# A change to a kernel

A Trainium2 kernel in raw Bass. Each change is traced through the code before it is run; then its result is given, and at the end why.

## The inputs

The reference program's inputs, by name, type and shape:

~~~text
L0_attn_a_x: float32 [1, 2048, 128]
L0_attn_a_Wq: float32 [128, 128]
L0_attn_a_bq: float32 [128]
L0_attn_a_Wk: float32 [128, 128]
L0_attn_a_bk: float32 [128]
L0_attn_a_Wv: float32 [128, 128]
L0_attn_a_bv: float32 [128]
L0_attn_a_Wo: float32 [128, 128]
L0_attn_a_bo: float32 [128]
L0_attn_a_projection: float32 [16, 32, 8]
L0_attn_b_Wq: float32 [128, 128]
L0_attn_b_bq: float32 [128]
L0_attn_b_Wk: float32 [128, 128]
L0_attn_b_bk: float32 [128]
L0_attn_b_Wv: float32 [128, 128]
L0_attn_b_bv: float32 [128]
L0_attn_b_Wo: float32 [128, 128]
L0_attn_b_bo: float32 [128]
L0_attn_b_g: float32 [16]
L0_attn_b_Wg1: float32 [64, 128]
L0_attn_b_bg1: float32 [64]
L0_attn_b_Wg2: float32 [16, 64]
L0_attn_b_bg2: float32 [16]
L0_ffn_prototypes: float32 [32, 128]
L0_ffn_B: float32 [32, 16, 128]
L0_ffn_A: float32 [32, 128, 16]
L0_ffn_bias: float32 [32, 128]
L0_ffn_temp: float32 []
L1_attn_a_w_attn: float32 [128, 384]
L1_attn_a_w_proj: float32 [128, 128]
L1_attn_b_Wq: float32 [128, 128]
L1_attn_b_bq: float32 [128]
L1_attn_b_Wk: float32 [128, 128]
L1_attn_b_bk: float32 [128]
L1_attn_b_Wv: float32 [128, 128]
L1_attn_b_bv: float32 [128]
L1_attn_b_Wr: float32 [128, 512]
L1_attn_b_br: float32 [512]
L1_attn_b_Wo: float32 [128, 128]
L1_attn_b_bo: float32 [128]
L1_ffn_Wg: float32 [128, 8]
L1_ffn_W1: float32 [8, 128, 256]
L1_ffn_W2: float32 [8, 256, 128]
~~~

## The kernel

This version passes the check below. Parts that the changes do not touch are left out, as marked.

~~~python
from contextlib import ExitStack
import concourse.bass as bass
from concourse import mybir
ALU = mybir.AluOpType
ACT = mybir.ActivationFunctionType
AX = mybir.AxisListType.X
F32 = mybir.dt.float32
F16 = mybir.dt.float16
I32 = mybir.dt.int32
U32 = mybir.dt.uint32
P = 128
T = 2048
D = 128
NT = T // P
TPC = 4
NC = NT // TPC
NFR = NC + 1
CT = TPC * P
H = 16
DH = D // H
NF = 32
# ... lines 22 to 30 left out
HG = 4
VW = DH + 1
# ... lines 33 to 37 left out
class Steps:
    def __init__(self, eng, sem):
        self.eng, self.sem = eng, sem
        self.base, self.n, self.reg, self.per = 0, 0, None, 0
    def done(self, ins):
        self.mark(ins)
        self.wait()
    def mark(self, ins):
        ins.then_inc(self.sem, 1)
        self.n += 1
    def wait(self):
        v = self.base + self.n
        self.eng.wait_ge(self.sem, v if self.reg is None else self.reg * self.per + v)
    def enter(self, reg, per):
        self.reg, self.per, self.base, self.n = reg, per, self.base + self.n, 0
    def leave(self, times):
        assert self.n == self.per, (self.n, self.per)
        self.base, self.n, self.reg = self.base + self.per * times, 0, None
def hybrid_kernel(nc, A, out, n_sub=8):
    ctx = ExitStack()
    with ctx:
        def sb(name, shape, dt=F32):
            return ctx.enter_context(nc.sbuf_tensor(name, shape, dt))
        def sem(name):
            return ctx.enter_context(nc.semaphore(name))
        banks = ctx.enter_context(nc.psum_tensor("banks", [P, 8, 512], F32))
        ps = [banks[:, i, :] for i in range(8)]
        X = sb("X", [P, NT + TPC, D])
# ... lines 66 to 72 left out
        ident = sb("ident", [P, P])
        ident16 = sb("ident16", [P, P], F16)
        ones = sb("ones", [P, P])
        xn = sb("xn", [P, TPC, D])
        xnT = sb("xnT", [P, CT])
        BIG = sb("BIG", [P, 2 * H * T], F16)
        W4K = sb("W4K", [P, 8, 512])
        big32 = BIG[:, :].bitcast(F32)
        def big_words(kib, *shape):
            size = 1
            for x in shape:
                size *= x
            flat = big32[:, int(kib * 256):int(kib * 256) + size]
            names = "abcd"[:len(shape)]
            return flat.rearrange("p (" + " ".join(names) + ") -> p " + " ".join(names), **dict(zip(names[1:], shape[1:])))
        a_wqkv = sb("a_wqkv", [P, 3 * D])
        a_wo = sb("a_wo", [P, D])
        a_proj = sb("a_proj", [P, H * NF])
        a_bqkv = sb("a_bqkv", [P, 3 * D])
        a_bo = sb("a_bo", [P, D])
# ... lines 93 to 99 left out
        b_wo = sb("b_wo", [P, D])
# ... lines 101 to 103 left out
        b_wg2 = big_words(62.5, D)[0:HID, :]
        b_gcol = sb("b_gcol", [P, 2])
        c_wqkv, c_wo = b_wqkv, b_wo
        r_wqkv, r_bqkv, r_wr, r_wo, r_bo = a_wqkv, a_bqkv, a_proj, a_wo, a_bo
        r_br = W4K[:, 5, :]
        m_wg = sb("m_wg", [P, E])
        qk = W4K[:, 0:2, :]
        qk_sq = W4K[:, 2:4, :]
        qkT = W4K[:, 4:6, :]
# ... lines 113 to 121 left out
        RQ = BIG[:, 0:H * T].rearrange("p (h t) -> p h t", h=H)
        RK = BIG[:, H * T:2 * H * T].rearrange("p (h t) -> p h t", h=H)
        vgrp = W4K[:, 0:4, :].rearrange("p a (t h w) -> p (a t) h w", h=HG, w=32)
        osb = W4K[:, 4, :]
        oden = sb("oden", [P, HG * 4])
        OT = sb("OT", [P, 17, 4, HG * DH])
        gsum = sb("gsum", [HID, NC])
        gmean = sb("gmean", [HID, 1])
        gexp = sb("gexp", [P, 2])
        gneg = sb("gneg", [P, 1])
        otm = OT[:, 0:16, :, :].rearrange("p s b w -> p s (b w)")
        phq = W4K[:, 0:4, :].rearrange("p a (t d) -> p (a t) d", d=D)
        phk = W4K[:, 4:8, :].rearrange("p a (t d) -> p (a t) d", d=D)
        cz = big_words(40, 2, CT)
        ce = big_words(44, 2, CT)
        causal = sb("causal", [P, P])
        blockm = sb("blockm", [P, H, VW])
        tq = big_words(48, D)
        tk = big_words(48.5, D)
# ... lines 141 to 147 stand in the diff
        hid = W4K[:, 0:4, :].rearrange("p (a f) t -> p a f t", a=2)
        xacc = xn
        logit = big_words(24, NT, E)
        prob = big_words(24.5, NT, E)
        ra = big_words(25.0, NT, E)
        rb = big_words(25.5, NT, E)
        rc = big_words(26.0, NT, E)
        gt = big_words(26.5, NT, E)
        tie = big_words(27.0, NT, E)
        gate = big_words(27.5, NT, E)
# ... lines 158 to 167 left out
        rr = W4K[:, 2, :]
        mx = W4K[:, 3, 0:H * NT + 1]
        mcopy = stk.rearrange("p (b k q) -> p b k q", b=4, k=4)
        m16 = W4K[:, 6, 0:P].bitcast(F16)
        n2 = sb("n2", [P, 2 * TPC * H])
        nrm = sb("nrm", [P, 2 * TPC * H])
        vaug = sb("vaug", [P, NT, H, VW])
        kvacc = big_words(49, 4, HG * VW)
        kvblk = big_words(50, 4, HG * VW)
        feat_k = big32[:, 0:TPC * 512].rearrange("p (t f) -> p t f", t=TPC)
# ... lines 178 to 184 stand in the diff
        x2 = sb("x2", [P, TPC])
        u2 = big_words(2, TPC, NP)
        nd2 = big_words(2.5, TPC, NP)
# ... lines 188 to 195 left out
        wa = big_words(3, TPC, NP)
        wb = big_words(3.5, TPC, NP)
        hw = W4K[:, 0:4, :]
        hwT = W4K[:, 4:8, :]
        u_sq = W4K[:, 0, :].rearrange("p (t d) -> p t d", t=TPC)
        wgt = big_words(4, TPC, NP)
        wgtT = big32[0:NP, 0:CT]
# ... lines 203 to 225 left out
        att_psum = sem("att_psum")
        att_ready = sem("att_ready")
# ... lines 228 to 233 stand in the diff
        top_ready = sem("top_ready")
        dist_ready = sem("dist_ready")
# ... lines 236 to 241 left out
        y_psum = sem("y_psum")
# ... lines 243 to 264 left out
        oT_taken = sem("oT_taken")
# ... lines 266 to 274 left out
        cstate_ready = sem("cstate_ready")
# ... lines 276 to 308 left out
        def rep(ap, n):
            return ap.unsqueeze(1).broadcast_to([ap.shape[0], n, *ap.shape[1:]])
        FFN0 = (1, 3)
        @block.sync
        def _(sp):
            sp.dma_start(X[:, 0:NT, :], A["x"].rearrange("(t p) d -> p t d", p=P)).then_inc(x_in, 16)
            sp.dma_start(a_wqkv[:, :], A["a_wqkv"]).then_inc(wa_in, 16)
            sp.dma_start(a_bqkv[:, :], A["a_bqkv"].partition_broadcast(P)).then_inc(wa_in, 16)
            sp.dma_start(a_bo[:, :], A["a_bo"].partition_broadcast(P)).then_inc(wa_in, 16)
            sp.dma_start(a_wo[:, :], A["a_wo"]).then_inc(wa_in, 16)
            sp.wait_ge(consts, 1)
            for h in range(H):
                sp.dma_start(a_proj[h * DH:(h + 1) * DH, h * NF:(h + 1) * NF], A["a_proj"][h]).then_inc(wa_in, 16)
# ... lines 322 to 337 left out
            def spread_queries(n):
                sp.wait_ge(qz_clear, 1)
                with sp.Fori(0, NC) as c:
                    sp.wait_ge(kq_ready, c * 4 + (16 * n + 4))
                    for j in range(HG):
                        rows = slice(32 * j, 32 * j + 32)
                        sp.dma_start(Qz[rows, j:H:HG, bass.ds(c * CT, CT)],
                                     KQ[rows, :, 0, bass.ds(c * CT, CT)]).then_inc(qz_ready, 16)
# ... lines 346 to 353 left out
            if n_sub > 4:
                sp.wait_ge(var_ready, 4)
                sp.dma_start(c_wqkv[:, :], A["c_wqkv"]).then_inc(wc_in, 16)
                sp.dma_start(c_wo[:, :], A["c_wo"]).then_inc(wc_in, 16)
# ... lines 358 to 370 left out
            sp.dma_start(out.rearrange("(t p) d -> p t d", p=P), X[:, 0:NT, :]).then_inc(stored, 16)
# ... lines 372 to 380 left out
        def _(pool):
            pool.memset(a_proj[:, :], 0.0).then_inc(consts, 1)
            pool.memset(ident[:, :], 0.0).then_inc(pool_step, 1)
# ... lines 384 to 389 left out
            pool.memset(vaug[:, :, :, :], 1.0).then_inc(consts, 1)
# ... lines 391 to 395 left out
            for m in (causal, below, blockm):
                pool.memset(m[:, :] if m is not blockm else m[:, :, :], 1.0).then_inc(pool_step, 1)
# ... lines 398 to 402 left out
            pool.affine_select(out=blockm[:, :, :], in_=blockm[:, :, :], compare_op=ALU.is_ge, fill=0.0, base=0,
                               pattern=[[-DH, H], [0, VW]], channel_multiplier=1).then_inc(pool_step, 1)
            pool.wait_ge(pool_step, 6)
            pool.affine_select(out=blockm[:, :, :], in_=blockm[:, :, :], compare_op=ALU.is_ge, fill=0.0, base=DH - 1,
                               pattern=[[DH, H], [0, VW]], channel_multiplier=-1).then_inc(consts, 1)
            pool.memset(Qz.bitcast(F32), 0.0).then_inc(qz_clear, 1)
            def group_values(n):
# ... lines 410 to 412 left out
                with pool.Fori(0, HG) as g:
                    pool.wait_ge(pv_done, g * (NC * NT) + (HG * NC * NT * n + 2))
                    pool.tensor_copy(vgrp[:, :, :, 0:VW], vaug[:, :, bass.ds(g * HG, HG), :]).then_inc(vgrp_ready, 1)
# ... lines 416 to 418 left out
            if n_sub > 4:
                with pool.Fori(0, NT) as t:
# ... lines 421 to 423 left out
                    pool.tensor_copy(tq[:, :], phq[:, bass.ds(t, 1), :].rearrange("p a d -> p (a d)")).then_inc(staged, 1)
                    pool.tensor_copy(tk[:, :], phk[:, bass.ds(t, 1), :].rearrange("p a d -> p (a d)")).then_inc(staged, 1)
            pool.sem_inc(xall_ready, 1)
            def keep_tokens(s, n):
                with pool.Fori(0, NC) as c:
                    pool.wait_ge(xT_ready, c + (NFR * s + 1))
                    pool.tensor_copy(xall[:, bass.ds(c * CT, CT)], xnT[:, :]).then_inc(xall_ready, 1)
# ... lines 431 to 440 left out
        def _(pe):
            def front(s, c):
                pe.wait_ge(xn_ready, c + (NFR * s + 1))
                for t in range(TPC):
                    mm = pe.transpose(ps[0][:, t * P:(t + 1) * P], xn[:, t, :], ident[:, :])
                mm.then_inc(xT_psum, 1)
            def transposed(s, c):
# ... lines 448 to 463 stand in the diff
                for t in range(TPC):
                    for j in range(3):
                        mm = pe.matmul(ps[2 + j][:, t * P:(t + 1) * P], xnT[:, t * P:(t + 1) * P],
# ... lines 467 to 480 left out
            def attend(n, keys, queries):
# ... lines 482 to 488 left out
                def chunk(g, qc, more):
                    i = g * NC + qc
                    for kt in range(NT):
# ... lines 492 to 510 left out
                        if kt in (2, 3, 4, 5):
                            b = kt - 2
                            if b == 0:
                                pe.wait_ge(oT_taken, i + ((HG * NC + 1) * n + 1))
# ... lines 515 to 524 left out
                pe.wait_ge(oT_taken, (HG * NC + 1) * n + HG * NC + 1)
# ... lines 526 to 530 left out
            with pe.Fori(0, NC) as c:
# ... lines 532 to 550 left out
                for f in range(4):
                    for t in range(TPC):
                        mm = pe.matmul(ps[7][:, f * HG * VW:(f + 1) * HG * VW], feat_k[:, t, f * P:(f + 1) * P],
# ... lines 554 to 557 left out
            for c in range(NC):
                for t in range(TPC):
                    for f in range(4):
                        mm = pe.matmul(ps[2][:, f * HG * VW:(f + 1) * HG * VW] if t == 0 else
                                       ps[2 + t][:, f * HG * VW:(f + 1) * HG * VW],
# ... lines 563 to 570 stand in the diff
                    transposed(s, c)
                    for t in range(TPC):
                        mm = pe.matmul(ps[1][:, t * NP:(t + 1) * NP], xnT[:, t * P:(t + 1) * P], f_proto[:, :],
                                       start=True, stop=True)
                    mm.then_inc(xp_psum, 1)
                    for t in range(TPC):
                        mm = pe.matmul(ps[2 + t][:, :], xnT[:, t * P:(t + 1) * P], f_B[:, :], start=True, stop=True)
                    mm.then_inc(h_psum, 1)
                    front(s, c + 1)
                    for t in range(TPC):
# ... lines 581 to 583 left out
                        for f in range(4):
                            mm = pe.transpose(ps[6 + t % 2][:, f * P:(f + 1) * P], hw[:, t, f * P:(f + 1) * P], ident[:, :])
                        mm.then_inc(hwT_psum, 1)
                    transposed(s, c + 1)
                    for t in range(TPC):
                        mm = pe.transpose(ps[0][0:NP, t * P:(t + 1) * P], wgt[:, t, :], ident[:, :])
# ... lines 590 to 598 left out
                    mm.then_inc(y_psum, 1)
# ... lines 600 to 603 left out
            if n_sub > 2:
                pe.wait_ge(wb_in, WB_IN)
                front(2, 0)
                with pe.Fori(0, NC) as c:
                    transposed(2, c)
                    pe.matmul(ps[7][0:HID, :], b_wg1[:, :], xnT[:, :], start=True, stop=True).then_inc(gate_psum, 1)
# ... lines 610 to 615 left out
                pe.wait_ge(qz_ready, 16 * HG * NC)
                pe.wait_ge(os_clear, 2)
# ... lines 618 to 626 stand in the diff
            pe.sem_inc(cadd_psum, 1)
            if n_sub > 4:
                pe.wait_ge(wc_in, WC_IN)
                front(4, 0)
                with pe.Fori(0, NC) as c:
                    transposed(4, c)
                    project_qkv(c_wqkv)
                    front(4, c + 1)
# ... lines 635 to 648 stand in the diff
                    pe.matmul(ps[6][:, 0:H * VW], tk, v_here.rearrange("p h v -> p (h v)"), start=True,
                              stop=True).then_inc(cadd_psum, 1)
                    pe.wait_ge(tqT_ready, t + 1)
# ... lines 652 to 663 stand in the diff
                    transposed(s, c)
                    pe.wait_ge(logit_ready, c + (NC * n + 1))
                    for t in range(TPC):
                        mm = pe.matmul(ps[1][:, t * E:(t + 1) * E], xnT[:, t * P:(t + 1) * P], m_wg[:, :], start=True, stop=True)
# ... lines 668 to 705 left out
            if n_sub > 6:
                pe.wait_ge(wr_in, WR_IN)
                def rotary(c, t):
                    pe.wait_ge(r_taken, c * TPC + (t + 1))
                    pe.matmul(ps[5 + t % 2], xnT[:, t * P:(t + 1) * P], r_wr[:, :], start=True, stop=True).then_inc(r_psum, 1)
# ... lines 711 to 730 left out
                with pe.Fori(0, H) as h:
                    with pe.Fori(0, NT // 2) as tp:
                        for b in range(2):
                            pe.wait_ge(mcopy_ready, h * NT + tp * 2 + (b + 1))
                            for k in (1, 2, 3, 0):
                                if k == 0:
                                    pe.wait_ge(mfold_ready, h * NT + tp * 2 + (b + 1))
                                mm = pe.matmul(ps[4 * b + k], RQ[:, bass.ds(h, 1), bass.ds(tp * (2 * P) + b * P, P)].rearrange("p a t -> p (a t)"),
                                               RK[:, bass.ds(h, 1), k * CT:(k + 1) * CT].rearrange("p a t -> p (a t)"), start=True, stop=True)
# ... lines 740 to 743 left out
                for a in range(2):
                    mm = pe.transpose(ps[5][:, a * P:(a + 1) * P], mx[:, a * P + 1:(a + 1) * P + 1], ident[:, :])
                mm.then_inc(mT_psum, 1)
                pe.wait_ge(mrow_ready, 32)
# ... lines 748 to 756 stand in the diff
        def _(act):
            def stats(s):
                act.wait_ge(var_ready, s + 1)
                act.activation(std[:, :], var[:, :], ACT.Sqrt).then_inc(std_ready, 1)
# ... lines 761 to 769 stand in the diff
                act.wait_ge(qk_norm2, c + 1)
                act.activation(nrm[:, :], n2[:, :], ACT.Sqrt).then_inc(qk_norm, 1)
                act.wait_ge(qkT_psum, c + 1)
# ... lines 773 to 780 stand in the diff
                with act.Fori(0, NC) as c:
                    act.wait_ge(top_ready, c + (NC * k + 1))
# ... lines 783 to 786 left out
                    for t in range(TPC):
                        act.wait_ge(hwT_psum, c * (TPC + 1) + ((NC * (TPC + 1)) * k + t + 1))
                        act.activation(hwT[:, t, :], ps[6 + t % 2][:, :], ACT.Copy).then_inc(hwT_ready, 1)
                    act.wait_ge(hwT_psum, c * (TPC + 1) + ((NC * (TPC + 1)) * k + TPC + 1))
                    act.activation(wgtT[:, :], ps[0][0:NP, :], ACT.Copy).then_inc(wgtT_ready, 1)
            proto_layer(1, 0)
            def take_cos(n, c):
                for g in range(HG):
                    act.wait_ge(stackT_psum, c * HG + (NC * HG * n + g + 1))
                    act.activation(KQ[:, g, :, bass.ds(c * CT, CT)],
                                   ps[5 + g % 2].bitcast(F16).rearrange("p (a t) -> p a t", a=2), ACT.Copy).then_inc(kq_ready, 1)
            def attend(n, scale):
                with act.Fori(0, HG) as g:
                    for qc in range(NC):
                        i = g * NC + qc
                        for kt in range(NT):
                            act.wait_ge(pv_done, i * NT + (NT * HG * NC * n + kt + 1))
                            for half in range(2):
                                u = 2 * kt + half
# ... lines 806 to 814 stand in the diff
                front(2, 0)
                with act.Fori(0, NC) as c:
                    act.wait_ge(gate_psum, c + 1)
                    act.activation(cz[0:HID, 0, :], ps[7][0:HID, :], ACT.Gelu, bias=b_bg1[:, 0:1],
                                   accum_out=gsum[:, bass.ds(c, 1)]).then_inc(gate_taken, 1)
# ... lines 820 to 823 left out
                act.wait_ge(glogit_psum, 1)
                act.wait_ge(gneg_ready, 1)
# ... lines 826 to 832 stand in the diff
                stats(4)
                front(4, 0)
# ... lines 835 to 837 left out
                    front(4, c + 1)
                    take_cos(1, c)
# ... lines 840 to 846 stand in the diff
                with act.Fori(0, NC) as c:
                    act.wait_ge(xall_ready, c + (NC * n + 2))
# ... lines 849 to 851 left out
                with act.Fori(0, NC) as c:
                    for e in range(E):
                        act.wait_ge(hid_psum, c * E + (NC * E * n + e + 1))
                        act.wait_ge(ye_psum, c * E + (NC * E * n + e + 1))
                        act.activation(hid[:, e % 2, :, :], banks[:, 2 + 2 * (e % 2):4 + 2 * (e % 2), :], ACT.Gelu).then_inc(hid_ready, 1)
# ... lines 857 to 861 left out
            if n_sub > 6:
                stats(6)
                front(6, 0)
                with act.Fori(0, NC) as c:
                    for t in range(TPC):
                        if t == TPC - 2:
                            front(6, c + 1)
                        for v in range(4):
                            act.wait_ge(rT_psum, c * (4 * TPC) + (4 * t + v + 1 + 8))
                            act.activation((RQ, RK)[v // 2][:, 8 * (v % 2):8 * (v % 2) + 8, bass.ds(c * CT + t * P, P)],
                                           ps[(1, 7)[v % 2]].bitcast(F16).rearrange("p (h t) -> p h t", h=8), ACT.Copy).then_inc(rT_act, 1)
                with act.Fori(0, H * NT // 4) as i:
                    for b in range(4):
                        act.wait_ge(mscore_psum, i * 4 + (b + 1))
                        act.wait_ge(max_ready, i * 4 + (b + 1))
# ... lines 877 to 883 stand in the diff
        def _(dve):
            steps = Steps(dve, dve_step)
            def stats(s):
                for t in range(NT):
                    ins = dve.bn_stats(stat6[:, t, :], X[:, t, :])
                steps.done(ins)
                half = 1.0 / 2
                dve.tensor_tensor(tmpa[:, :], stat6[:, :, 1], stat6[:, :, 4], ALU.add).then_inc(dve_step, 1)
                dve.tensor_tensor(tmpb[:, :], stat6[:, :, 1], stat6[:, :, 4], ALU.subtract).then_inc(dve_step, 1)
                dve.tensor_tensor(var[:, :], stat6[:, :, 2], stat6[:, :, 5], ALU.add).then_inc(dve_step, 1)
                steps.n += 3
                steps.wait()
                dve.tensor_scalar(mean[:, 0:NT], tmpa[:, :], half, None, ALU.mult).then_inc(dve_step, 1)
                dve.scalar_tensor_tensor(tmpb[:, :], tmpb[:, :], 0.25, tmpb[:, :], ALU.mult, ALU.mult).then_inc(dve_step, 1)
                dve.tensor_scalar(var[:, :], var[:, :], 1.0 / D, LN_EPS, ALU.mult, ALU.add).then_inc(dve_step, 1)
                steps.n += 3
                steps.wait()
                dve.tensor_tensor(var[:, :], var[:, :], tmpb[:, :], ALU.add).then_inc(var_ready, 1)
                dve.wait_ge(std_ready, s + 1)
                steps.done(dve.reciprocal(rstd[:, 0:NT], std[:, :]))
            def front(s, c):
                if not isinstance(c, int) or s > 0:
                    dve.wait_ge(xT_psum, c + NFR * s)
                for t in range(TPC):
                    ins = dve.tensor_scalar(xn[:, t, :], X[:, bass.ds(c * TPC + t, 1), :].rearrange("p a d -> p (a d)"),
                                            mean_at(c, t), rstd_at(c, t), ALU.subtract, ALU.mult)
                ins.then_inc(xn_ready, 1)
# ... lines 911 to 918 left out
            def x_chunk(c):
                return X[:, bass.ds(c * TPC, TPC), :]
            def b4(ap):
                return ap.rearrange("p (t d) -> p t d", t=TPC)
# ... lines 923 to 930 left out
            def take_qkv(n, c, bias, v):
# ... lines 932 to 936 left out
                steps.wait()
            def head_norms(n, c, op, guard):
                steps.done(dve.tensor_tensor(qk_sq, qk, qk, ALU.mult))
                dve.tensor_reduce(n2[:, :], qk_sq.rearrange("p a (g d) -> p (a g) d", d=DH), AX, ALU.add).then_inc(qk_norm2, 1)
# ... lines 941 to 945 left out
            def stack_cos(q, k, scale):
                halves = cos_q.rearrange("p g (r d) -> p g r d", d=DH), cos_k.rearrange("p g (r d) -> p g r d", d=DH)
                for a, src in enumerate((q, k)):
                    high = halves[a][:, :, 0:2, :] if a == 0 else halves[a][:, :, 0:3:2, :]
                    low = halves[a][:, :, 2 - a, :]
                    src = src.rearrange("p (g d) -> p g d", d=DH)
                    steps.done(dve.tensor_scalar(high, src.unsqueeze(2).broadcast_to([P, TPC * H, 2, DH]), scale, None, ALU.mult))
                    ins = dve.scalar_tensor_tensor(low, src, scale, halves[a][:, :, 0, :], ALU.mult, ALU.subtract)
                    if a == 0:
                        steps.mark(ins)
                ins.then_inc(stack_ready, 1)
            front(0, 0)
            with dve.Fori(0, NC) as c:
                steps.enter(c, 6)
                take_qkv(0, c, a_bqkv, att_v)
                head_norms(0, c, ALU.add, 1e-8).then_inc(qkn_ready, 1)
                front(0, c + 1)
                for r in range(8):
                    dve.wait_ge(feat_psum, c * 8 + (r + 1))
                    dst = feat_k[:, r, :] if r < 4 else feat_q[:, r - 4, bass.ds(c * CT, CT)]
                    dve.tensor_scalar(dst, ps[2 + r % 3][:, :], 0.0, 0.1, ALU.max, ALU.add).then_inc(feat_done, 1)
                dve.wait_ge(kv_psum, c + 1)
                kv = kvacc[:, :, :].rearrange("p f v -> p (f v)")
                dve.tensor_tensor(kv, ps[7][:, 0:4 * HG * VW], kv, ALU.add).then_inc(chunk_done, 1)
                dve.wait_ge(chunk_done, c + 1)
            steps.leave(NC)
            front_left(0)
            for j in range(HG):
                ins = dve.tensor_copy(kvblk[j * NF:(j + 1) * NF, :, j * VW:(j + 1) * VW], kvacc[j * NF:(j + 1) * NF, :, j * VW:(j + 1) * VW])
# ... lines 975 to 985 stand in the diff
                    o = ps[2 + t][:, 0:4 * HG * VW].rearrange("p (h v) -> p h v", v=VW)
                    steps.mark(dve.tensor_scalar(den[:, t, :], o[:, :, DH], 1e-6, None, ALU.max))
                steps.wait()
# ... lines 989 to 998 stand in the diff
            steps.mark(dve.tensor_copy(p2b[:, :], ps[7][:, 0:NP]))
            steps.done(dve.tensor_scalar(invt[:, :], f_temp[:, :], -1.0, None, ALU.mult))
# ... lines 1001 to 1003 left out
            def proto_layer(s, k):
                stats(s)
                front(s, 0)
                with dve.Fori(0, NC) as c:
                    steps.enter(c, 19)
                    dve.wait_ge(xn_ready, c + (NFR * s + 1))
                    xsq = u_sq
                    steps.done(dve.tensor_tensor(xsq, xn[:, :, :], xn[:, :, :], ALU.mult))
                    steps.done(dve.tensor_reduce(x2[:, :], xsq, AX, ALU.add))
                    steps.done(dve.tensor_tensor(u2[:, :, :], rep(p2b[:, :], TPC), col(x2[:, :], NP), ALU.add))
# ... lines 1014 to 1020 left out
                    steps.wait()
                    carry()
                    for t in range(TPC):
                        steps.mark(dve.max_index(idx8[:, t, :], top8[:, t, :], nd2[:, t, :]))
                    steps.wait()
# ... lines 1026 to 1030 left out
                    steps.done(dve.tensor_scalar(w1[:, :], e2[:, :], 1.0, None, ALU.add))
                    steps.done(dve.reciprocal(w1[:, :], w1[:, :]))
                    steps.done(dve.tensor_tensor(w2[:, :], w1[:, :], e2[:, :], ALU.mult))
                    for t in range(TPC):
                        dve.tensor_scalar(wa[:, t, :], iota_n[:, :], idxf[:, t, 0:1], w1[:, t:t + 1], ALU.is_equal, ALU.mult)
                        ins = dve.tensor_scalar(wb[:, t, :], iota_n[:, :], idxf[:, t, 1:2], w2[:, t:t + 1], ALU.is_equal, ALU.mult)
                    steps.done(ins)
                    steps.done(dve.tensor_tensor(wgt[:, :, :], wa[:, :, :], wb[:, :, :], ALU.add))
                    dve.wait_ge(h_psum, c + (NC * k + 1))
                    for t in range(TPC):
# ... lines 1041 to 1047 stand in the diff
                def normalised(slot):
                    o = ps[7].rearrange("p (b j w) -> p b j w", b=4, j=HG)
                    steps.done(dve.reciprocal(oden[:, :].rearrange("p (b j) -> p b j", b=4), o[:, :, :, DH]))
                    dve.tensor_tensor(slot.rearrange("p b (j d) -> p b j d", d=DH), o[:, :, :, 0:DH],
                                      col(oden[:, :].rearrange("p (b j) -> p b j", b=4), DH), ALU.mult).then_inc(oT_taken, 1)
                with dve.Fori(0, HG * NC) as i:
                    steps.enter(i, 1)
                    dve.wait_ge(oT_psum, i + ((HG * NC + 1) * n + 1))
                    normalised(OT[:, bass.ds(i, 1), :, :].rearrange("p a b w -> p (a b) w"))
                    dve.wait_ge(pv_done, i * NT + (NT * HG * NC * n + NT + 2))
                    dve.tensor_copy(osb, ps[6]).then_inc(os_ready, 1)
                steps.leave(HG * NC)
# ... lines 1060 to 1076 stand in the diff
                dve.wait_ge(wb_in, WB_IN)
                stats(2)
                for m in (cos_q, cos_k):
                    steps.done(dve.memset(m[:, :, 3 * DH:32], 0.0))
                dve.tensor_scalar(gneg[:, :], b_gcol[:, 1:2], -1.0, None, ALU.mult).then_inc(gneg_ready, 1)
                front(2, 0)
                with dve.Fori(0, NC) as c:
                    steps.enter(c, 10)
                    take_qkv(1, c, b_bqkv, vaug[:, bass.ds(c * TPC, TPC), :, :])
# ... lines 1086 to 1089 left out
                steps.leave(NC)
                front_left(2)
                dve.wait_ge(gate_taken, NC)
                steps.done(dve.tensor_reduce(gmean[:, :], gsum[:, :], AX, ALU.add))
# ... lines 1094 to 1098 left out
                dve.tensor_scalar(b_wo[:, :], b_wo[:, :], gneg[:, 0:1], None, ALU.mult).then_inc(wo_ready, 1)
# ... lines 1100 to 1105 left out
            if n_sub > 4:
                stats(4)
                for m in (cos_q, cos_k):
                    steps.done(dve.memset(m[:, :, 3 * DH:32], 0.0))
                dve.memset(cstate, 0.0).then_inc(cstate_ready, 1)
                front(4, 0)
                with dve.Fori(0, NC) as c:
                    steps.enter(c, 6)
                    dve.wait_ge(qkv_psum, c + (2 * NC + 1))
                    dve.tensor_scalar(cz, banks[:, 2:4, :], 0.0, None, ALU.min).then_inc(cmin_ready, 1)
                    here = bass.ds(c * TPC, TPC)
                    steps.mark(dve.tensor_copy(vaug[:, here, :, 0:DH], ps[4].rearrange("p (t h d) -> p t h d", t=TPC, h=H)))
                    front(4, c + 1)
                    dve.wait_ge(cexp_ready, c + 1)
                    for a, ph in enumerate((phq, phk)):
                        steps.mark(dve.scalar_tensor_tensor(ph[:, here, :], b4(ps[2 + a]), 0.0, b4(ce[:, a, :]), ALU.max, ALU.add))
                    steps.wait()
                    stack_cos(phq[:, here, :].rearrange("p t d -> p (t d)"), phk[:, here, :].rearrange("p t d -> p (t d)"), S_PHI)
# ... lines 1124 to 1134 stand in the diff
                    dve.wait_ge(co_psum, t + 1)
                    o = ps[7][:, 0:H * VW].rearrange("p (h v) -> p h v", v=VW)
                    steps.done(dve.tensor_scalar(nrm[:, 0:H], o[:, :, DH], 1e-6, None, ALU.add))
                    steps.done(dve.reciprocal(nrm[:, 0:H], nrm[:, 0:H]))
                    dve.tensor_tensor(otm[:, bass.ds(t, 1), :].rearrange("p a (h d) -> p (a h) d", d=DH), o[:, :, 0:DH],
# ... lines 1140 to 1147 stand in the diff
                with dve.Fori(0, NC) as c:
                    front(s, c + 1)
                    dve.wait_ge(logit_psum, c + (NC * n + 1))
                    dve.tensor_scalar(logit[:, bass.ds(c * TPC, TPC), :], ps[1][:, 0:TPC * E].rearrange("p (t e) -> p t e", e=E),
# ... lines 1152 to 1157 left out
                steps.done(dve.tensor_reduce(r16[:, :], rb, AX, ALU.add))
                steps.done(dve.reciprocal(r16[:, :], r16[:, :]))
                steps.mark(dve.tensor_tensor(prob, rb, col(r16[:, :], E), ALU.mult))
                steps.mark(dve.memset(thr[:, :], 0))
                steps.done(dve.memset(bitv[:, :], 1 << (BITS - 1)))
                rounds = BITS * n + n
                def count(r):
                    steps.wait()
                    dve.tensor_reduce(cnt[:, :], gt.rearrange("p t e -> p e t"), AX, ALU.add).then_inc(count_in, 1)
# ... lines 1167 to 1179 left out
                steps.wait()
# ... lines 1181 to 1183 left out
                for shift in (1, 2, 4, 8):
                    steps.wait()
# ... lines 1186 to 1190 left out
                dve.tensor_scalar(need[:, :], ps[1][:, 0:E], -1.0, float(CAP), ALU.mult, ALU.add).then_inc(tie_in, 1)
# ... lines 1192 to 1209 left out
                with dve.Fori(0, NC) as c:
# ... lines 1211 to 1213 left out
                    for e in range(E):
                        dve.wait_ge(ye_psum, c * E + (NC * E * n + e + 3))
                        for t in range(TPC):
                            ins = dve.scalar_tensor_tensor(xacc[:, t, :], ps[6 + e % 2][:, t * P:(t + 1) * P], gch[:, t, e:e + 1],
                                                           xacc[:, t, :], ALU.mult, ALU.add)
                        ins.then_inc(ye_taken, 1)
# ... lines 1220 to 1224 left out
            if n_sub > 6:
# ... lines 1226 to 1231 left out
                steps.wait()
# ... lines 1233 to 1235 left out
                with dve.Fori(0, NC) as c:
# ... lines 1237 to 1240 left out
                    for t in range(TPC):
                        rq, rk = rot_q[:, t % 2, :, :], rot_k[:, t % 2, :, :]
                        dve.wait_ge(r_psum, c * TPC + (t + 1))
                        dve.tensor_tensor(rr, ps[5 + t % 2], r_br, ALU.add).then_inc(r_taken, 1)
# ... lines 1245 to 1268 left out
                with dve.Fori(0, H * NT // 4) as i:
                    for b in range(4):
# ... lines 1271 to 1275 left out
                        row_max((b - 1) % 4, bass.ds(i * 4 + b, 1)).then_inc(max_ready, 1)
# ... lines 1277 to 1332 left out
~~~

## The check

Each version is built for the chip and then run in the instruction-level simulator with its race detector on. The run must end, and the outputs must be finite and agree with the reference within bounds. A version can fail by a data race, a semaphore race, a deadlock, NaN or inf, wrong values, a read of memory that it has not written, or a refusal by the build. The simulator fills memory that was never written with NaN and refuses most reads of bytes that still belong to an earlier tile.

## Change 1, to the kernel above

~~~diff
--- before.py
+++ after.py
@@ -141,7 +141,7 @@
         tqT = big_words(49, P)
         cstate = big_words(50, H, VW)
         cadd = big_words(51, H, VW)
-        amask = big32[:, 8192:8192 + H * P].rearrange("p (h q) -> p h q", h=H)
+        amask = big_words(32, 2, H, P)
         xall = big32[:, 0:T]
         m_w1 = big_words(8, E, FF)
         m_w2 = big_words(16, E, FB, D)
@@ -178,7 +178,7 @@
         feat_q = big32[:, 4096:4096 + 4 * T].rearrange("p (f t) -> p f t", f=4)
         att_v = vaug[:, 0:TPC, :, :]
         den = sb("den", [P, TPC, H])
-        att, attT = xn, xnT
+        attT = xnT[:, :], xn[:, :, :].rearrange("p t d -> p (t d)")
         p2b = sb("p2b", [P, NP])
         invt = sb("invt", [P, 1])
         iota_n = sb("iota_n", [P, NP])
@@ -228,6 +228,7 @@
         attT_psum = sem("attT_psum")
         attT_ready = sem("attT_ready")
         out_psum = sem("out_psum")
+        out_taken = sem("out_taken")
         p2_psum = sem("p2_psum")
         sq_ready = sem("sq_ready")
         xp_psum = sem("xp_psum")
@@ -448,16 +449,28 @@
                 pe.wait_ge(xT_ready, c + (NFR * s + 1))
             def front_left(s):
                 transposed(s, NC)
-            def project_out(n, w, src, c):
-                pe.wait_ge(attT_ready, c + (n + 1))
+            def att_transposed(n, c, att):
                 for t in range(TPC):
-                    mm = pe.matmul(ps[1][:, t * P:(t + 1) * P], src[:, t * P:(t + 1) * P], w, start=True, stop=True)
+                    mm = pe.transpose(ps[6 * (c % 2)][:, t * P:(t + 1) * P], att(c, t), ident[:, :])
+                mm.then_inc(attT_psum, 1)
+            def project_out(n, w, c):
+                pe.wait_ge(attT_ready, n + c + 1)
+                if c >= 2:
+                    pe.wait_ge(out_taken, n + c - 1)
+                for t in range(TPC):
+                    mm = pe.matmul(ps[1 + 6 * (c % 2)][:, t * P:(t + 1) * P], attT[c % 2][:, t * P:(t + 1) * P], w,
+                                   start=True, stop=True)
                 mm.then_inc(out_psum, 1)
-            def att_transposed(n, c):
-                pe.wait_ge(att_ready, c + (n + 1))
-                for t in range(TPC):
-                    mm = pe.transpose(ps[0][:, t * P:(t + 1) * P], att[:, t, :], ident[:, :])
-                mm.then_inc(attT_psum, 1)
+            def project_attention(n, w, att):
+                for c in range(NC + 1):
+                    if c < NC:
+                        att_transposed(n, c, att)
+                    if c > 0:
+                        project_out(n, w, c - 1)
+            def tile_of(c, t):
+                return otm[:, c * TPC + t, :]
+            def heads_of(c, t):
+                return OT[:, 1 + c:1 + HG * NC:NC, t, :]
             pe.wait_ge(consts, CONSTS)
             pe.wait_ge(wa_in, WA_IN)
             def project_qkv(w):
@@ -563,8 +576,11 @@
                                        feat_q[:, f, (c * TPC + t) * P:(c * TPC + t + 1) * P], kvblk[:, f, :],
                                        start=True, stop=True)
                 mm.then_inc(att_psum, 1)
-                att_transposed(0, c)
-                project_out(0, a_wo[:, :], attT, c)
+                if c > 0:
+                    project_out(0, a_wo[:, :], c - 1)
+                pe.wait_ge(att_ready, c + 1)
+                att_transposed(0, c, tile_of)
+            project_out(0, a_wo[:, :], NC - 1)
             def proto_layer(s, k):
                 front(s, 0)
                 with pe.Fori(0, NC) as c:
@@ -618,9 +634,8 @@
                 attend(0, lambda g, j, kt: KQ[:, bass.ds(g, 1), 1, kt * P:(kt + 1) * P].rearrange("p a t -> p (a t)"),
                        lambda g, j, qc: Qz[:, bass.ds(g * HG + j, 1), bass.ds(qc * CT, CT)].rearrange("p a t -> p (a t)"))
                 pe.wait_ge(wo_ready, 1)
-                with pe.Fori(0, NC) as c:
-                    att_transposed(NC, c)
-                    project_out(NC, b_wo[:, :], attT, c)
+                pe.wait_ge(oT_taken, HG * NC + 2)
+                project_attention(NC, b_wo[:, :], heads_of)
             if n_sub > 3:
                 proto_layer(3, 1)
             pe.sem_inc(tqT_psum, 1)
@@ -635,14 +650,15 @@
                     transpose_cos(1, c)
                 front_left(4)
                 pe.wait_ge(qz_ready, 2 * 16 * HG * NC)
-                with pe.Fori(0, NT) as t:
+                def tile_scores(t):
                     here = bass.ds(t * P, P)
-                    v_here = vaug[:, bass.ds(t, 1), :, :].rearrange("p a h v -> p (a h) v")
                     pe.wait_ge(amask_ready, t + 1)
                     for h in range(H):
                         g, j = h // HG, h % HG
                         mm = pe.matmul(ps[g][:, j * P:(j + 1) * P], KQ[:, g, 1, here], Qz[:, h, here], start=True, stop=True)
                     mm.then_inc(cs_psum, 1)
+                def tile_out(t, b):
+                    v_here = vaug[:, bass.ds(t, 1), :, :].rearrange("p a h v -> p (a h) v")
                     pe.wait_ge(staged, 2 * t + 2)
                     pe.wait_ge(cstate_ready, t + 1)
                     pe.transpose(ps[5][:, 0:P], tq, ident[:, :]).then_inc(tqT_psum, 1)
@@ -652,12 +668,19 @@
                     pe.matmul(ps[7][:, 0:H * VW], tqT, cstate.rearrange("p h v -> p (h v)"), start=True, stop=True)
                     pe.wait_ge(amask_ready, t + 2)
                     for h in range(H):
-                        mm = pe.matmul(ps[7][:, h * VW:(h + 1) * VW], amask[:, h, :], v_here[:, h, :], start=False, stop=True,
+                        mm = pe.matmul(ps[7][:, h * VW:(h + 1) * VW], amask[:, b, h, :], v_here[:, h, :], start=False, stop=True,
                                        skip_group_check=True)
                     mm.then_inc(co_psum, 1)
-                with pe.Fori(0, NC) as c:
-                    att_transposed(2 * NC, c)
-                    project_out(2 * NC, c_wo[:, :], attT, c)
+                tile_scores(0)
+                with pe.Fori(0, NT // 2 - 1) as i:
+                    for b in range(2):
+                        tile_scores(i * 2 + (b + 1))
+                        tile_out(i * 2 + b, b)
+                tile_scores(NT - 1)
+                tile_out(NT - 2, 0)
+                tile_out(NT - 1, 1)
+                pe.wait_ge(cstate_ready, NT + 1)
+                project_attention(2 * NC, c_wo[:, :], tile_of)
             def experts(s, n):
                 front(s, 0)
                 with pe.Fori(0, NC) as c:
@@ -748,9 +771,8 @@
                 pe.wait_ge(os_clear, 4)
                 attend(1, lambda g, j, kt: RK[:, bass.ds(g * HG + j, 1), kt * P:(kt + 1) * P].rearrange("p a t -> p (a t)"),
                        lambda g, j, qc: RQ[:, bass.ds(g * HG + j, 1), bass.ds(qc * CT, CT)].rearrange("p a t -> p (a t)"))
-                with pe.Fori(0, NC) as c:
-                    att_transposed(3 * NC, c)
-                    project_out(3 * NC, r_wo[:, :], attT, c)
+                pe.wait_ge(oT_taken, 2 * (HG * NC + 1) + 1)
+                project_attention(3 * NC, r_wo[:, :], heads_of)
             if n_sub > 7:
                 experts(7, 1)
         @block.scalar
@@ -761,9 +783,10 @@
             def front(s, c):
                 act.wait_ge(xT_psum, c + (NFR * s + 1))
                 act.activation(xnT[:, :], ps[0][:, :], ACT.Copy).then_inc(xT_ready, 1)
-            def att_out(n, c):
-                act.wait_ge(attT_psum, c + (n + 1))
-                act.activation(attT[:, :], ps[0][:, :], ACT.Copy).then_inc(attT_ready, 1)
+            def att_out(n):
+                for c in range(NC):
+                    act.wait_ge(attT_psum, n + c + 1)
+                    act.activation(attT[c % 2], ps[6 * (c % 2)], ACT.Copy).then_inc(attT_ready, 1)
             stats(0)
             front(0, 0)
             with act.Fori(0, NC) as c:
@@ -773,8 +796,7 @@
                 act.activation(qkT[:, 0, :], ps[5][:, :], ACT.Copy).then_inc(act_step, 1)
                 act.activation(qkT[:, 1, :], ps[6][:, :], ACT.Copy).then_inc(qkT_ready, 1)
                 front(0, c + 1)
-            for c in range(NC):
-                att_out(0, c)
+            att_out(0)
             def proto_layer(s, k):
                 stats(s)
                 front(s, 0)
@@ -806,9 +828,6 @@
                                 act.wait_ge(scores_ready, i * (2 * NT) + (2 * NT * HG * NC * n + u + 1))
                                 act.activation(probs[:, kt % 2, 2 * half:2 * half + 2, :],
                                                banks[:, 2 * (u % 3):2 * (u % 3) + 2, :], ACT.Exp, scale=scale).then_inc(exp_done, 1)
-            def project_out(n):
-                with act.Fori(0, NC) as c:
-                    att_out(n, c)
             act.sem_inc(exp_done, 2)
             if n_sub > 2:
                 stats(2)
@@ -826,7 +845,7 @@
                 act.activation(gexp[:, 0:1], ps[7][:, 0:1], ACT.Exp, scale=-1.0, bias=gneg[:, 0:1]).then_inc(act_step, 1)
                 act.activation(gexp[:, 1:2], b_gcol[:, 0:1], ACT.Exp, scale=-1.0).then_inc(gexp_ready, 1)
                 attend(0, 1.0 / (S_COS * S_COS * DH ** 0.5))
-                project_out(NC)
+                att_out(NC)
             if n_sub > 3:
                 proto_layer(3, 1)
             if n_sub > 4:
@@ -840,7 +859,7 @@
                 with act.Fori(0, NT) as t:
                     act.wait_ge(tqT_psum, t + 2)
                     act.activation(tqT, ps[5][:, 0:P], ACT.Copy).then_inc(tqT_ready, 1)
-                project_out(2 * NC)
+                att_out(2 * NC)
             def experts(s, n):
                 stats(s)
                 front(s, 0)
@@ -877,7 +896,7 @@
                         act.activation(mcopy[:, b, 1:4, :], banks[:, 4 * (b % 2) + 1:4 * (b % 2) + 4, :], ACT.Copy,
                                        scale=1.0 / (S_ROT * S_ROT)).then_inc(mcopy_ready, 1)
                 attend(1, 1.0 / (S_ROT * S_ROT * (DH + RD) ** 0.5))
-                project_out(3 * NC)
+                att_out(3 * NC)
             if n_sub > 7:
                 experts(7, 1)
         @block.vector
@@ -975,11 +994,13 @@
                 if j < HG - 1:
                     steps.done(ins)
             ins.then_inc(kvblk_ready, 1)
-            def add_out(n, c, bias, psum, ready):
-                dve.wait_ge(ready, c + (n + 1))
-                steps.done(dve.tensor_tensor(x_chunk(c), b4(psum), x_chunk(c), ALU.add))
+            def add_projection(n, c, bias):
+                dve.wait_ge(out_psum, n + c + 1)
+                x = X[:, c * TPC:(c + 1) * TPC, :]
+                dve.tensor_tensor(x, b4(ps[1 + 6 * (c % 2)]), x, ALU.add).then_inc(out_taken, 1)
                 if bias is not None:
-                    steps.done(dve.tensor_tensor(x_chunk(c), x_chunk(c), rep(bias, TPC), ALU.add))
+                    dve.wait_ge(out_taken, n + c + 1)
+                    steps.mark(dve.tensor_tensor(x, x, rep(bias, TPC), ALU.add))
             for c in range(NC):
                 dve.wait_ge(att_psum, c + 1)
                 for t in range(TPC):
@@ -989,10 +1010,13 @@
                 steps.done(dve.reciprocal(den[:, :, :], den[:, :, :]))
                 for t in range(TPC):
                     o = ps[2 + t][:, 0:4 * HG * VW].rearrange("p (h v) -> p h v", v=VW)
-                    ins = dve.tensor_tensor(att[:, t, :].rearrange("p (h d) -> p h d", h=H), o[:, :, 0:DH],
+                    ins = dve.tensor_tensor(otm[:, c * TPC + t, :].rearrange("p (h d) -> p h d", h=H), o[:, :, 0:DH],
                                             col(den[:, t, :], DH), ALU.mult)
                 ins.then_inc(att_ready, 1)
-                add_out(0, c, a_bo[:, :], ps[1][:, :], out_psum)
+                if c > 0:
+                    add_projection(0, c - 1, a_bo[:, :])
+            add_projection(0, NC - 1, a_bo[:, :])
+            steps.wait()
             dve.wait_ge(wf_in, WF_IN)
             dve.tensor_tensor(u2[:, 0, :], f_proto[:, :], f_proto[:, :], ALU.mult).then_inc(sq_ready, 1)
             dve.wait_ge(p2_psum, 1)
@@ -1041,7 +1065,8 @@
                         dve.tensor_tensor(hw[:, t, :].rearrange("p (n r) -> p n r", r=RANK),
                                           ps[2 + t][:, :].rearrange("p (n r) -> p n r", r=RANK),
                                           col(wgt[:, t, :], RANK), ALU.mult).then_inc(hw_ready, 1)
-                    add_out(NC * k, c, None, ps[6][:, :], y_psum)
+                    dve.wait_ge(y_psum, c + (NC * k + 1))
+                    steps.done(dve.tensor_tensor(x_chunk(c), b4(ps[6]), x_chunk(c), ALU.add))
                 steps.leave(NC)
             proto_layer(1, 0)
             def attend(n):
@@ -1060,17 +1085,13 @@
                 dve.wait_ge(oT_psum, (HG * NC + 1) * (n + 1))
                 normalised(OT[:, HG * NC, :, :])
                 dve.wait_ge(oT_taken, (HG * NC + 1) * (n + 1) + 1)
-            def project_attention(n, bias, by_token=False):
-                with dve.Fori(0, NC) as c:
-                    steps.enter(c, 2 if bias is not None else 1)
-                    if by_token:
-                        dve.tensor_copy(att[:, :, :], otm[:, bass.ds(c * TPC, TPC), :]).then_inc(att_ready, 1)
-                    else:
-                        dve.tensor_copy(att[:, :, :].rearrange("p b (g w) -> p g b w", g=HG),
-                                        OT[:, 1:17, :, :].rearrange("p (g q) b w -> p g q b w", q=NC)[:, :, bass.ds(c, 1), :, :]
-                                        .rearrange("p g a b w -> p g (a b) w")).then_inc(att_ready, 1)
-                    add_out(n, c, bias, ps[1], out_psum)
-                steps.leave(NC)
+            def project_attention(n, bias):
+                for c in range(NC):
+                    add_projection(n, c, bias)
+                if bias is None:
+                    dve.wait_ge(out_taken, n + NC)
+                else:
+                    steps.wait()
             dve.sem_inc(os_ready, 1)
             dve.sem_inc(oT_taken, 1)
             if n_sub > 2:
@@ -1124,11 +1145,11 @@
                     dve.tensor_copy(scrap[:, :], nrm[:, 0:1]).then_inc(v_ready, 1)
                 steps.leave(NC)
                 front_left(4)
-                with dve.Fori(0, NT) as t:
-                    steps.enter(t, 3)
+                def tile_masked(t, b):
                     dve.wait_ge(cs_psum, t + 1)
-                    dve.scalar_tensor_tensor(amask, banks[:, 0:4, :].rearrange("p g (j q) -> p (g j) q", j=HG),
+                    dve.scalar_tensor_tensor(amask[:, b, :, :], banks[:, 0:4, :].rearrange("p g (j q) -> p (g j) q", j=HG),
                                              1.0 / (S_PHI * S_PHI), rep(causal[:, :], H), ALU.mult, ALU.mult).then_inc(amask_ready, 1)
+                def tile_out(t):
                     dve.wait_ge(cadd_psum, t + 2)
                     steps.mark(dve.tensor_tensor(cadd.rearrange("p h v -> p (h v)"), ps[6][:, 0:H * VW],
                                                  blockm[:, :, :].rearrange("p h v -> p (h v)"), ALU.mult))
@@ -1140,8 +1161,17 @@
                                       col(nrm[:, 0:H], DH), ALU.mult)
                     dve.tensor_tensor(cstate, cstate, cadd, ALU.add).then_inc(cstate_ready, 1)
                     dve.wait_ge(cstate_ready, t + 2)
-                steps.leave(NT)
-                project_attention(2 * NC, None, by_token=True)
+                tile_masked(0, 0)
+                with dve.Fori(0, NT // 2 - 1) as i:
+                    steps.enter(i, 6)
+                    for b in range(2):
+                        tile_masked(i * 2 + (b + 1), 1 - b)
+                        tile_out(i * 2 + b)
+                steps.leave(NT // 2 - 1)
+                tile_masked(NT - 1, 1)
+                tile_out(NT - 2)
+                tile_out(NT - 1)
+                project_attention(2 * NC, None)
             def experts(s, n):
                 stats(s)
                 front(s, 0)
~~~

### Trace

1. Hunks in order.
   - `amask` becomes two buffers at 32 KiB of BIG.
   - `attT` becomes the pair xnT, xn, and `att` goes. Semaphore `out_taken` is new.
   - PE: `att_transposed` writes bank 0 or 6 and `project_out` bank 1 or 7. `tile_of` and `heads_of` read OT directly.
   - PE sublayer 0 loop is skewed by one chunk. Sublayers 2, 4 and 6 call `project_attention`. The sublayer 4 tile loop is skewed, with scores one tile ahead.
   - ACT: `att_out` is unrolled over two banks.
   - DVE: `add_projection` replaces `add_out`; sublayer 0 writes `otm`; the proto layer adds inline; the tile loop is split into `tile_masked` and `tile_out`, with `enter(i, 6)`.

2. Sizes. `amask` is 2*16*128 = 4096 words = 16 KiB, so it covers 32..48 KiB; `tq` starts at 48. Buffer 1 covers 40..48, which is `cz` (40..44) and `ce` (44..48). Are those live? ACT reads `cz` before `cexp_ready`, which DVE waits for in every chunk, and DVE itself reads `ce` before `steps.wait()`. `tile_masked(1, 1)` comes after that loop, so they are dead. Placement of KQ, Qz and the cos buffers is left out. OT is 17*128 words per partition, and `otm[:, c*TPC+t, :]` has 4*32 = 128 columns, right for D.

3. Sublayer 0 on PE. c=0: products in banks 2..5, wait `att_ready` 1, T0 into bank 0. c=1: products, P0 (wait `attT_ready` 1, bank 1), wait `att_ready` 2, T1 into bank 6. c=2: products, P1 (`attT_ready` 2, bank 7), T2 into bank 0. Has ACT left bank 0? P0 already waited for `attT_ready` 1. c=3: P2 waits `out_taken` 1 and rewrites bank 1; T3 goes to bank 6, whose reader P1 covered. Tail P3 waits `out_taken` 2 for bank 7. DVE gives those increments at its c=1 and c=2, before it needs P2 or P3, so no cycle forms.

4. Products of chunk c+1 rewrite banks 2..5 only after `pe.wait_ge(att_ready, c + 1)`, whose increment is on DVE's last read. DVE rewrites `den` after `att_psum` c+1, which PE reaches only after `att_ready` c. The wait that went with `add_out` is thus replaced.

5. The attT buffers. ACT writes attT[0] for c=2 after `attT_psum` 3, that is after T2; P0 precedes T2 and matmuls complete in program order, as the Trainium skill's TensorE page says. For attT[1] = xn at c=3, P1 precedes T3. At c=1, could xn still feed the last `front(0, NC)`? PE's transposes of it precede T1, and ACT waits on T1. Later `front(1, 0)` on DVE rewrites xn after `out_psum` 4, hence after P3 read it.

6. Bank 7 and p2. DVE copies `ps[7][:, 0:NP]` after `p2_psum`. PE's matmul for it is left out; its source `u2[:, 0, :]` is marked by `sq_ready`, which DVE issues after `add_projection(0, NC - 1, ...)` and `steps.wait()`. No printed line shows a conflict.

7. `add_projection`: the sum increments `out_taken`; with a bias DVE waits for n+c+1 before the in-place add, and closes with `steps.wait()` or `out_taken` n+NC. Bases 0, 4, 8, 12 match four increments per sublayer on `out_psum`, `attT_psum`, `attT_ready` and `out_taken`. `project_out` at c reuses the bank of c-2 and waits n+c-1, exactly that chunk's increment.

8. Proto layer: the inline add waits `c + (NC * k + 1)` as before with base NC*k, and has one step, so the 19 is unchanged.

9. Sublayer 2. `oT_taken` starts at 1 and gets 17 in `attend`: 18 = `HG * NC + 2`. Sublayer 6: 35 = `2 * (HG * NC + 1) + 1`. Bank 7's reader is the `normalised` op that increments it. Bank 6 is read by `tensor_copy(osb, ps[6])`, marked `os_ready` and issued before the final `normalised`; DVE is strict FIFO and the final `oT_psum` depends on osb. Banks 0 and 1 held scores, read by Exp, whose output the values product needs.

10. `heads_of`: `OT[:, 1 + c:17:4, t, :]`; c=0 gives slots 1,5,9,13 and c=3 gives 4,8,12,16. The old copy put OT[1+4g+c][b][w] at att[b][32g+w]: the same order. The operand is [128, 4, 32] with a step of 512 fp32. Does transpose take it? Partitions come from dim 0 and later dims are free steps, which the SBUF page states is the general form. The Trainium skill does not say whether the builder compares ranks with the 2-D output; the printed lines flatten other PE operands, so some risk stays open.

11. Sublayer 4 tiles. PE: S0, then i=0: S1 O0(b0) S2 O1(b1); i=3: S7 O6 S8 O7; i=6: S13 O12 S14 O13; then S15, O14(0), O15(1). DVE: M0(0); i=0: M1(1) O0 M2(0) O1; i=6: M13(1) O12 M14(0) O13; then M15(1), O14, O15. Buffer parity is t%2 on both sides.
   - S(t) waits `amask_ready` t+1, that is M(t-1), which has read banks 0..3. M(t) waits `cs_psum` t+1. For t=1: S1 needs 2, met by M0. O0 on PE needs `amask_ready` 2, already met. The initial 1 is given outside the printed lines, but the old S0 asked for it too.
   - M2 rewrites buffer 0: DVE's O0 waited `co_psum` 1, the completion of PE's reader. M15 against O13: `co_psum` 14 was waited for.

12. Banks 5, 6, 7: PE O(t) waits `cstate_ready` t+1, given after DVE's O(t-1) read banks 6 and 7 in FIFO order; the old loop had this same dependence. Bank 5: PE waited `tqT_ready` t+1 before leaving tile t. Pool's waits for tq are left out; `staged`, `tqT_psum` and `cadd_psum` still step once per tile as before.

13. Steps in that loop: each `tile_out` has three, so 6 per trip, matching `enter(i, 6)`; the tails run on plain integers after `leave`. Expressions such as `(i*2+b)*P` resemble the existing `i * NT` with `i = g*NC+qc`.

14. `cstate_ready` is 1 from the memset plus 16 = 17 = `NT + 1`, so otm is complete when T0 reads it. M15 has freed banks 0 and 1, as `amask_ready` 17 was waited for in O15.

15. Weighing. No printed line leaves an unordered pair or an unmet count. The riskiest new access is ACT's write into xn as attT[1], closed by P1 standing before T3 and by DVE's `out_psum` wait before `front`. What remains is the rank of `heads_of` in the transpose and the hidden placement of data in 40..48 KiB. The forecast is a pass.

Verdict before the run: it passes the check (chance of passing: 81 in 100).

### Result

The version was refused by the build.

~~~text
AssertionError: matmul: the stationary operand (lhsT) lowers to [[2176, 128], [512, 4], [1, 32]], which must be a [K, M] pattern with exactly one free dimension (got 3 dims including the partition dim); slice or rearrange lhsT so its free dims merge (the compiler back end: "RHS AP can only have one free dimension")
  line 441, in hybrid_kernel: @block.tensor
  line 638, in _: project_attention(NC, b_wo[:, :], heads_of)
  line 467, in project_attention: att_transposed(n, c, att)
  line 454, in att_transposed: mm = pe.transpose(ps[6 * (c % 2)][:, t * P:(t + 1) * P], att(c, t), ident[:, :])
~~~

## Trying a fix

The message names the stationary operand of `pe.transpose` in `att_transposed`, reached from sublayer 2's `project_attention`. `heads_of` returns `OT[:, 1 + c:1 + HG * NC:NC, t, :]`. A slot of OT is 4 * 32 = 128 words and the slice steps four slots, so the pattern is [2176, 128], [512, 4], [1, 32]. The two free dimensions merge only if the step were 32, so three dimensions stay where one free dimension is allowed. Step 10 derived this pattern but feared only a rank comparison with the output. Sublayer 6 passes the same function. The operand has to be one run of 32 columns per head group. Four transposes per tile, each to partitions 32g to 32g + 31, supply that and still read OT directly, without the old DVE copy.

~~~diff
--- before.py
+++ after.py
@@ -452,5 +452,6 @@
             def att_transposed(n, c, att):
                 for t in range(TPC):
-                    mm = pe.transpose(ps[6 * (c % 2)][:, t * P:(t + 1) * P], att(c, t), ident[:, :])
+                    for rows, src in att(c, t):
+                        mm = pe.transpose(ps[6 * (c % 2)][rows, t * P:(t + 1) * P], src, ident[:, :])
                 mm.then_inc(attT_psum, 1)
             def project_out(n, w, c):
@@ -469,7 +470,7 @@
                         project_out(n, w, c - 1)
             def tile_of(c, t):
-                return otm[:, c * TPC + t, :]
+                return [(slice(0, P), otm[:, c * TPC + t, :])]
             def heads_of(c, t):
-                return OT[:, 1 + c:1 + HG * NC:NC, t, :]
+                return [(slice(32 * g, 32 * g + 32), OT[:, 1 + g * NC + c, t, :]) for g in range(HG)]
             pe.wait_ge(consts, CONSTS)
             pe.wait_ge(wa_in, WA_IN)
~~~

Each head-group operand now lowers to [2176, 128], [1, 32], and its 32 output rows fill one quadrant in the order that `b_wo` and `r_wo` expect. Only the last transpose of a chunk increments `attT_psum`, so the counts stand. Sublayers 0 and 4 keep one full transpose. The new risk is whether the builder takes transposes that start at partitions 32, 64 and 96; the 32-wide head slots of `vgrp` make such outputs likely elsewhere. A race hidden behind the refusal is also possible. Chance of passing: 80 in 100.

The patched version was refused by the build.

~~~text
DOES NOT COMPILE: (Matmult: I-1601)Source Kernel "kernel:"File "kernel.py",line 455 [INTERNAL_ERROR] [NCC_IBIR151] PSUM partition on transpose matrix multiplication outputs must be 0, got partition 32 instead!
[cut]
~~~

### A second try, on top of the first

The first try's cause held and its operands now build. Its patch fell short: a check of the compiler back end that the first refusal hid rejects the output that this patch chose. The message reports a transpose matrix multiplication whose output starts at PSUM partition 32 where it must be 0. In `heads_of`, group g = 0 gives rows 0 to 31 and g = 1 gives rows 32 to 63, so the second `pe.transpose` of a tile is the first to start at 32; groups 2 and 3 would start at 64 and 96. The refusal speaks of transposes only. A plain matmul computes `lhsT.T @ rhs`, so with `ident` as the moving operand it gives the same transpose, as an ordinary output that, with its 32 rows, may start at any quadrant. The repair uses it in `att_transposed`, which serves all four callers. The message is cut.

~~~diff
--- before.py
+++ after.py
@@ -453,5 +453,5 @@
                 for t in range(TPC):
                     for rows, src in att(c, t):
-                        mm = pe.transpose(ps[6 * (c % 2)][rows, t * P:(t + 1) * P], src, ident[:, :])
+                        mm = pe.matmul(ps[6 * (c % 2)][rows, t * P:(t + 1) * P], src, ident[:, :], start=True, stop=True)
                 mm.then_inc(attT_psum, 1)
             def project_out(n, w, c):
~~~

Every product is a value times one plus zeros, so finite OT values give the transposed tile, and each output fills a single quadrant or the whole column block. Every matmul is its own closed group, and the semaphore counts do not move. The Trainium skill's TensorE page allows ordinary outputs at partitions 32j. What remains is rounding in the fp32 product, the builder's view of several closed groups in one bank, and a race that the refusals still hide. Chance of passing: 83 in 100.

The patched version passed the check.

The run confirms that the build takes matmuls with `ident` at partitions 32, 64 and 96 and finds no race behind the refusals; the patched version was not run on a chip. The patch cures the fault for the check. Direct reads of OT stay, but sublayers 2 and 6 need four products a tile, and all four sublayers give up transpose mode. "All four callers" is wrong: two call sites serve four sublayers.

## Why change 1 failed

Outside the DoubleRow modes, the build admits a stationary operand only as a [K, M] pattern with one free dimension once its free dims merge, and `pe.transpose` passes its data as that operand. Before the change, DVE's `tensor_copy` regrouped the head groups into `att`, and PE read contiguous rows `att[:, t, :]`. A second rule, from the compiler back end, showed in the first try: the PSUM output of a float32 transpose, as here, must start at partition 0. An ordinary float32 matmul, as in the second try, is not bound by it.

On a chip. The build refuses this version, so no program exists and nothing reaches a chip.

The trace in hindsight. Step 10 went wrong. It derived the right operand and asked "Does transpose take it?", then leaned on "Partitions come from dim 0 and later dims are free steps". That is the general encoding of an operand and does not settle how many free dimensions the stationary side may have. The remaining doubt was framed as whether ranks match the 2-D output, and step 15 left it as a leftover risk.

The printed code gave a hint: PE operands that keep an extra dimension from a `bass.ds(..., 1)` slice, such as `KQ[:, bass.ds(g, 1), 1, kt * P:(kt + 1) * P].rearrange("p a t -> p (a t)")`, are flattened to one free dimension, and the removed copy turned four separate runs of 32 into one row of 128.

Step 12 has a wrong count beside the cause: it says that `staged` steps once per tile. Pool increments it twice per tile, for `tq` and for `tk`, and PE waits for `2 * t + 2`. The change leaves both as they were, so nothing fails from it.

To carry over. When a change removes a regrouping copy and hands PE a strided view as the transposed or stationary operand, write out its step and count pairs and check that the free dimensions merge into exactly one. If the view is split into pieces instead, check where each output starts: a float32 transpose, as here, must start at PSUM partition 0.
